# A change to a kernel

A Trainium2 kernel in raw Bass. Each change is traced through the code before it is run; then its result is given, and at the end why.

## The inputs

From the reference program:

~~~python
kernel_name = 'mk_adj_resnorm_d1_adj_512_ba9077'
_drawn_inputs = setup_inputs
def setup_inputs(seed: int = 0):
    np.random.seed(seed)
    _w = jnp.asarray
    def _rec_inputs():
        import jax
        import jax.numpy as jnp
        _gk = jax.random.key(seed)
        x = 7.22e-05 + 1 * jax.random.normal(jax.random.fold_in(_gk, 1), (128, 64, 512), jnp.float32)
        _a = jax.random.bernoulli(jax.random.fold_in(_gk, 2), 0.125, (64, 64))
        _a = jnp.logical_or(_a, jnp.swapaxes(_a, -1, -2))
        _a = jnp.logical_or(_a, jnp.eye(64, dtype=bool))
        adj = _a.astype(jnp.int32)
        return x, adj
    x, adj = _rec_inputs()
    def _L0_gnn_setup():
        import jax, jax.numpy as jnp
        import numpy as np
        LEAKY_ALPHA = 0.01
        NEG_INF = -1000000000.0
        LN_EPS = 1e-05
        def _gat_heads(x, adj, W, a):
            O = W.shape[-1]
            Wh = jnp.einsum('bnf,hfo->bhno', x, W)
            f1 = jnp.einsum('bhno,ho->bhn', Wh, a[:, :O])
            f2 = jnp.einsum('bhno,ho->bhn', Wh, a[:, O:])
            e = f1[:, :, :, None] + f2[:, :, None, :]
            e = jnp.where(e > 0, e, LEAKY_ALPHA * e)
            e = jnp.where(adj[None, None] > 0, e, NEG_INF)
            attn = jax.nn.softmax(e, axis=-1)
            return jnp.einsum('bhnm,bhmo->bhno', attn, Wh)
        key = jax.random.key(seed)
        ks = jax.random.split(key, 10)
        B, N, F_in, F_hid, H, F_out, D_ff = (8, 2048, 512, 512, 4, 512, 512)
        s = 0.05
        return {'enc_inputs': jax.random.normal(ks[0], (B, N, F_in), jnp.float32), 'adj': jax.random.randint(ks[1], (N, N), 0, 2, jnp.int32), 'W_heads': jax.random.normal(ks[2], (H, F_in, F_hid), jnp.float32) * s, 'a_heads': jax.random.normal(ks[3], (H, 2 * F_hid), jnp.float32) * s, 'W_out': jax.random.normal(ks[4], (H * F_hid, F_out), jnp.float32) * s, 'a_out': jax.random.normal(ks[5], (2 * F_out,), jnp.float32) * s, 'w1': jax.random.normal(ks[6], (F_out, D_ff), jnp.float32) * s, 'b1': jnp.zeros((D_ff,), jnp.float32), 'w2': jax.random.normal(ks[7], (D_ff, F_out), jnp.float32) * s, 'b2': jnp.zeros((F_out,), jnp.float32), 'ln_gamma': jnp.ones((F_out,), jnp.float32), 'ln_beta': jnp.zeros((F_out,), jnp.float32)}
    _L0_gnn_all = _L0_gnn_setup()
    _L0_gnn_in = {k: v for k, v in _L0_gnn_all.items() if k in ('W_heads', 'a_heads', 'W_out', 'a_out', 'w1', 'b1', 'w2', 'b2', 'ln_gamma', 'ln_beta', )}
    del _L0_gnn_all
    return {
        "x": x,
        "adj": adj,
        "L0_gnn_W_heads": _L0_gnn_in["W_heads"],
        "L0_gnn_a_heads": _L0_gnn_in["a_heads"],
        "L0_gnn_W_out": _L0_gnn_in["W_out"],
        "L0_gnn_a_out": _L0_gnn_in["a_out"],
        "L0_gnn_w1": _L0_gnn_in["w1"],
        "L0_gnn_b1": _L0_gnn_in["b1"],
        "L0_gnn_w2": _L0_gnn_in["w2"],
        "L0_gnn_b2": _L0_gnn_in["b2"],
        "L0_gnn_ln_gamma": _L0_gnn_in["ln_gamma"],
        "L0_gnn_ln_beta": _L0_gnn_in["ln_beta"],
    }
def setup_inputs(seed=0):
    import zlib
    import numpy as np
    out = dict(_drawn_inputs(seed))
    spreads = {'L0_gnn_b1': (0.0, 0.1),
     'L0_gnn_b2': (0.0, 0.1),
     'L0_gnn_ln_gamma': (1.0, 0.2),
     'L0_gnn_ln_beta': (0.0, 0.1)}
    factors = {}
    for name, (base, spread) in spreads.items():
        noise = np.random.default_rng([zlib.crc32(name.encode()), seed]).standard_normal(out[name].shape)
        drawn = base * np.exp(spread * noise) if base else spread * noise
        out[name] = jnp.asarray(drawn.astype(out[name].dtype))
    for name, factor in factors.items():
        out[name] = (out[name] * factor).astype(out[name].dtype)
    return out
~~~

## The kernel

This version passes the check below. Parts that the changes do not touch are left out, as marked.

~~~python
# ... lines 1 to 6 stand in the diff
    ALU, ACT = mybir.AluOpType, mybir.ActivationFunctionType
    AX = mybir.AxisListType.X
    P = 128
    N = adj.shape[0]
    NH, F, O = w_heads.shape
    FT = F // P
    OT = O // P
    CB = 4
    CP = CB // 2
    T = CB * N
    CHUNKS = x.shape[0] // T
    TILES = NH * OT
    GQ = FT * CP
# ... lines 20 to 23 left out
    DT = w1.shape[1] // P
    EPS = 1e-5
    x_v = x.rearrange("(a p) f -> p a f", p=P)
    mid_v = mid.rearrange("(a p) f -> p a f", p=P)
    assert w1.shape == (O, DT * P) and w2.shape == (DT * P, F) and DT == FT and O == F
    assert CB == NH and 2 * N == P and T == 256 and F == 512 and O == 512 and CHUNKS % 2 == 0 and CHUNKS > 4
    with ExitStack() as ctx:
        def sb(name, shape, dt=F32):
            return ctx.enter_context(nc.sbuf_tensor(name, shape, dt))
        def sem(name):
            return ctx.enter_context(nc.semaphore(name))
# ... lines 35 to 40 stand in the diff
            with nc.sbuf_tensor("w1_raw", [P, FT, DT * P], F32) as w1_raw, \
                    nc.sbuf_tensor("w2_raw", [P, DT, F], F32) as w2_raw:
                pass
            w1_lo, w2_lo = sb_ff("w1_lo", [P, FT, DT * P], F32R), sb_ff("w2_lo", [P, DT, F], F32R)
            hid_hi, hid_lo = sb_ff("hid_hi", [P, DT, T], F32R), sb_ff("hid_lo", [P, DT, T], F32R)
            x_again = sb_ff("x_again", [P, 2, CP, F])
            ob = sb_ff("ob", [P, CP, F])
            xb = sb_ff("xb", [P, CP, F])
            y, z, res = sb_ff("y", [P, CP, F]), sb_ff("z", [P, CP, F]), sb_ff("res", [P, CP, F])
            sb_ff("unused_wo", [P, 6, F])
            w1_hi, w2_hi = sb_ff("w1_hi", [P, FT, DT * P], F32R), sb_ff("w2_hi", [P, DT, F], F32R)
            b2_row, gamma_row, beta_row = (sb_ff("b2_row", [P, F]), sb_ff("gamma_row", [P, F]),
                                           sb_ff("beta_row", [P, F]))
            hid = sb_ff("hid", [P, 2, T])
            sb_ff("unused_wh", [P, 4, F])
            o_in = sb_ff("o_in", [P, 2, CP, F])
            ot_hi, ot_lo = sb_ff("ot_hi", [P, FT, T], F32R), sb_ff("ot_lo", [P, FT, T], F32R)
        wh_lo = sb("wh_lo", [P, NH, FT, O], F32R)
        wo_lo = sb("wo_lo", [P, TILES, O], F32R)
        wh_hi = sb("wh_hi", [P, NH, FT, O], F32R)
        x_split = sb("x_split", [P, CB, F], F32R)
        attn_t_hi = sb("attn_t_hi", [P, CP, NH, P], F32R)
        attn_t_lo = sb("attn_t_lo", [P, CP, NH, P], F32R)
        wo_hi = sb("wo_hi", [P, TILES, O], F32R)
        u = sb("u", [P, FT, 2 * NH])
        a_row = sb("a_row", [P, 2, O])
        x_dup = sb("x_dup", [P, F])
# ... lines 68 to 73 stand in the diff
        h_hi = sb("h_hi", [P, RING, T], F32R)
        h_lo = sb("h_lo", [P, RING, T], F32R)
        logits = sb("logits", [P, CP, 2 * NH])
        logits2 = sb("logits2", [P, 2, CP])
        attn2 = sb("attn2", [P, CP, N])
# ... lines 79 to 81 left out
        t_hi = sb("t_hi", [P, O], F32R)
        t_lo = sb("t_lo", [P, O], F32R)
        o_buf = sb("o_buf", [P, O])
        row_max = sb("row_max", [P, CP * NH])
        row_sum = sb("row_sum", [P, CP * NH])
        row_inv = sb("row_inv", [P, CP * NH])
# ... lines 88 to 96 left out
        ident = sb("ident", [P, P])
        same_batch = sb("same_batch", [P, P], F32R)
        node_ident = sb("node_ident", [P, N])
        with nc.sbuf_tensor("adj_i", [P, N], mybir.dt.int32) as adj_i:
            pass
        limit = sb("limit", [P, N])
        def bank(name):
            return ctx.enter_context(nc.psum_tensor(name, [P, 512], F32))
        t_ps = [[bank(f"t_ps{k}{p}") for p in range(CP)] for k in range(2)]
# ... lines 106 to 119 stand in the diff
        logits_ps, logits_sb = sem("logits_ps"), sem("logits_sb")
        diag_done, spread_ps, scores_done, exps_done = (
            sem("diag_done"), sem("spread_ps"), sem("scores_done"), sem("exps_done"))
        attn_done, attn_t_ps, attn_t_hi_done, attn_t_lo_done = (
            sem("attn_done"), sem("attn_t_ps"), sem("attn_t_hi_done"), sem("attn_t_lo_done"))
        front_step = sem("front_step")
        g_ps, g_hi_done, g_lo_done = sem("g_ps"), sem("g_hi_done"), sem("g_lo_done")
        h_ps_done, h_exp, h_min, h_elu, h_hi_done, h_lo_done, t_done = (
            sem("h_ps_done"), sem("h_exp"), sem("h_min"), sem("h_elu"), sem("h_hi_done"), sem("h_lo_done"),
            sem("t_done"))
        logits2_done, diag2_done, spread2_ps, scores2_done, exps2_done, attn2_done = (
            sem("logits2_done"), sem("diag2_done"), sem("spread2_ps"), sem("scores2_done"), sem("exps2_done"),
            sem("attn2_done"))
        attn2_t_ps, attn2_t_hi_done, attn2_t_lo_done = (
            sem("attn2_t_ps"), sem("attn2_t_hi_done"), sem("attn2_t_lo_done"))
        t_hi_done, t_lo_done, o_ps, o_exp, o_min, o_elu = (
            sem("t_hi_done"), sem("t_lo_done"), sem("o_ps"), sem("o_exp"), sem("o_min"), sem("o_elu"))
        tail_step = sem("tail_step")
        w_in, row_in, o_load, x_load, store = (
            sem("w_in"), sem("row_in"), [sem(f"o_load{k}") for k in range(2)],
            [sem(f"x_load{k}") for k in range(2)], [sem(f"store{p}") for p in range(CP)])
        w_hi_done, w_lo_done = sem("w_hi_done"), sem("w_lo_done")
        ot_ps_done, ot_hi_done, ot_lo_done = sem("ot_ps_done"), sem("ot_hi_done"), sem("ot_lo_done")
        hid_ps_done, hid_done, hid_hi_done, hid_lo_done = (
            sem("hid_ps_done"), sem("hid_done"), sem("hid_hi_done"), sem("hid_lo_done"))
        y_ps_done, ob_done, xb_done = sem("y_ps_done"), sem("ob_done"), sem("xb_done")
        y_done, mean_done, std_done, z_done = sem("y_done"), sem("mean_done"), sem("std_done"), sem("z_done")
        mean2_done, std2_done, res_done, eps_done = (
            sem("mean2_done"), sem("std2_done"), sem("res_done"), sem("eps_done"))
        stats_done, inv_done = [sem(f"stats_done{k}") for k in range(2)], [sem(f"inv_done{k}") for k in range(2)]
        scaled, aggr_turn = sem("scaled"), sem("aggr_turn")
        block = ctx.enter_context(nc.Block())
        f2_hi, f2_lo = (s[:, :].rearrange("p (a h) -> p a h", a=CP) for s in (row_max, row_sum))
        attn_flat = attn[:, :, :, :, :].rearrange("p d a h n -> p (d a h n)")
# ... lines 154 to 160 stand in the diff
        attn_t_from = lambda e: x_ps[0][both_halves[e], :].rearrange("p (k n) -> p k n", n=P)
        def after(eng, what, count):
            if not isinstance(count, int) or count > 0:
                eng.wait_ge(what, count)
# ... lines 165 to 167 left out
        def chunks(eng, iteration):
            iteration(0, 0, first=True, last=False)
            iteration(1, 1, first=False, last=False)
            with eng.Fori(1, CHUNKS // 2 - 1, 1) as i:
                iteration(i * 2, 0, first=False, last=False)
                iteration(i * 2 + 1, 1, first=False, last=False)
            iteration(CHUNKS - 2, 0, first=False, last=False)
            iteration(CHUNKS - 1, 1, first=False, last=True)
        @block.sync
        def _(sp):
            for half in range(2):
                sp.dma_start(adj_i[half * N:(half + 1) * N, :], adj).then_inc(adj_in, 16)
            def load_wo(k):
                part = slice(k * HALF, (k + 1) * HALF)
# ... lines 182 to 188 stand in the diff
            def load_x_t(c, p):
                if p == 0:
                    after(sp, attn_t_ps, c)
                sp.dma_start(attn_flat[:, p * F:(p + 1) * F], x_t[bass.ts(c * CP + p, P), :])\
                    .then_inc(x_t_in, 16)
            def front(c):
                for p in range(CP):
                    load_x_t(c, p)
                for b in range(CB):
                    load_x(c, b)
            def tail(c):
                for p in range(CP):
                    sp.wait_ge(o_elu, c * CP + p + 1)
                    sp.dma_start(mid[bass.ts(c * CP + p, P), :], o_buf[:, :]).then_inc(mid_out, 16)
            def iteration(c, par, first, last):
                if not last:
                    front(c + 1)
                if last:
                    sp.wait_ge(g_ps, CHUNKS * GQ)
                    load_o(0, 0)
                    load_o(1, 1)
                    sp.wait_ge(h_ps_done, LAST * TILES + 2 * OT)
                    sp.dma_start(w1_raw[:, :, :], w1.rearrange("(a p) d -> p a d", p=P)).then_inc(w_in, 16)
                    sp.dma_start(w2_raw[:, :, :], w2.rearrange("(a p) f -> p a f", p=P)).then_inc(w_in, 16)
                if not first:
                    tail(c - 1)
            def load_o(c, par):
                after(sp, ot_ps_done, (c - 1) * CP)
                after(sp, ob_done, (c - 1) * CP)
                sp.wait_ge(mid_out, (c + 1) * CP * 16)
                sp.dma_start(o_in[:, par, :, :], mid_v[:, bass.ds(c * CP, CP), :]).then_inc(o_load[par], 16)
            def load_x_again(c, par):
                after(sp, xb_done, (c - 1) * CP)
                sp.dma_start(x_again[:, par, :, :], x_v[:, bass.ds(c * CP, CP), :]).then_inc(x_load[par], 16)
            def save(c):
                for p in range(CP):
                    sp.wait_ge(res_done, c * CP + p + 1)
                    sp.dma_start(out[bass.ts(c * CP + p, P), :], res[:, p, :]).then_inc(store[p], 16)
            def ff_iteration(c, par, first, last):
                if not last and not first:
                    load_o(c + 1, 1 - par)
                    load_x_again(c + 1, 1 - par)
                if isinstance(c, int) and c == 1:
                    tail(LAST)
# ... lines 233 to 257 stand in the diff
                sp.dma_start(to[:, :], row.partition_broadcast(P)).then_inc(row_in, 16)
            load_x_again(0, 0)
            load_x_again(1, 1)
            chunks(sp, ff_iteration)
            save(LAST)
            for p in range(CP):
                sp.wait_ge(store[p], 16 * CHUNKS)
        @block.tensor
        def _(pe):
            mm, transpose = nc.tensor.matmul, nc.tensor.transpose
            def logits_of(c):
                pe.wait_ge(x_t_in, (c + 1) * CP * 16)
                after(pe, g_lo_done, c * GQ - 1)
                for p in range(CP):
                    for ft in range(FT):
                        last = mm(x_ps[0][:, p * 2 * NH:(p + 1) * 2 * NH],
                                  attn_flat[:, p * F + ft * P:p * F + (ft + 1) * P], u[:, ft, :],
                                  start=ft == 0, stop=ft == FT - 1)
                last.then_inc(logits_ps, 1)
            def spread(c):
                pe.wait_ge(diag_done, (c + 1) * 2)
                for k in range(2):
                    last = mm(x_ps[0][:, :], same_batch[:, :], diag[:, k, :, :, :].rearrange("p a h n -> p (a h n)"),
                              start=k == 0, stop=k == 1)
                last.then_inc(spread_ps, 1)
            def transpose_attn(c):
                pe.wait_ge(attn_done, c + 1)
                for p in range(CP):
                    for g in range(NH // 2):
                        k = p * NH // 2 + g
                        last = transpose(x_ps[0][:, k * P:(k + 1) * P], two_heads[:, p, g, :], ident[:, :])
                last.then_inc(attn_t_ps, 1)
            def gather(c, q):
                ft, p = q // CP, q % CP
                if q == 0:
                    pe.wait_ge(attn_t_lo_done, c * 2 + 2)
                    pe.wait_ge(x_lo_done, (c + 1) * CB)
                if q < 2:
                    after(pe, h_elu, c * TILES - 1 + q)
                elif q == 3:
                    after(pe, o_elu, (c - 1) * CP)
                elif q > 3:
                    pe.wait_ge(g_lo_done, c * GQ + q - 3)
                for b in range(2):
                    to = g_banks[q % 4][:, b * T:(b + 1) * T]
                    xb = x_split[:, 2 * p + b, ft * P:(ft + 1) * P]
                    mm(to, xb, attn_t_hi[:, p, :, b * N:(b + 1) * N], start=True, stop=False)
                    last = mm(to, xb, attn_t_lo[:, p, :, b * N:(b + 1) * N], start=False, stop=True)
                last.then_inc(g_ps, 1)
            def head(c, v):
                h, ot = v // OT, v % OT
                after(pe, h_elu, c * TILES + v - 1)
                to = h_ps[v % 2][:, 0:T]
                if v == 1:
                    pe.wait_ge(g_lo_done, (c + 1) * GQ)
                for ft in range(FT):
                    if v == 0:
                        pe.wait_ge(g_lo_done, c * GQ + max((ft + 1) * CP, 5))
                    w_hi = wh_hi[:, h, ft, ot * P:(ot + 1) * P]
                    w_lo = wh_lo[:, h, ft, ot * P:(ot + 1) * P]
                    mm(to, w_hi, g_hi[:, h, ft, :], start=ft == 0, stop=False)
# ... lines 319 to 334 left out
            def spread2(c, in_loop):
                pe.wait_ge(diag2_done, c + 1)
                if in_loop:
                    pe.wait_ge(g_lo_done, (c + 2) * GQ)
# ... lines 339 to 347 left out
            def attend2(c, p):
# ... lines 349 to 356 left out
                mm(to, attn2_t_lo[:, p, :], t_hi[:, :], start=False, stop=True).then_inc(o_ps, 1)
            def iteration(c, par, first, last):
# ... lines 359 to 365 left out
                for v in range(TILES):
                    if first and v % OT == 0:
                        pe.wait_ge(wh_lo_done, FT * (v // OT + 1))
# ... lines 369 to 387 left out
            def transpose_o(c, par, turn, p):
                if p == 0:
                    pe.wait_ge(o_load[par], turn * 16)
                after(pe, ot_lo_done, c * CP + p)
                for ft in range(FT):
                    last = transpose(ot_ps[:, ft * P:(ft + 1) * P], o_in[:, par, p, ft * P:(ft + 1) * P],
                                     ident[:, :])
                last.then_inc(ot_ps_done, 1)
            def hidden(c, dt):
                if dt == 0:
                    pe.wait_ge(ot_lo_done, (c + 1) * CP)
                after(pe, hid_done, c * DT + dt - 1)
                to = hid_ps[dt % 2][:, 0:T]
                for ft in range(FT):
                    a, b = (w[:, ft, dt * P:(dt + 1) * P] for w in (w1_hi, w1_lo))
                    mm(to, a, ot_hi[:, ft, :], start=ft == 0, stop=False)
                    mm(to, a, ot_lo[:, ft, :], start=False, stop=False)
                    end = mm(to, b, ot_hi[:, ft, :], start=False, stop=ft == FT - 1)
                end.then_inc(hid_ps_done, 1)
            def result(c, p):
                after(pe, y_done, (c - 1) * CP + p + 1)
                if first_of(c):
                    pe.wait_ge(t_lo_done, LAST * CP)
                for dt in range(DT):
# ... lines 412 to 415 left out
                    mm(to, a, w2_hi[:, dt, :], start=dt == 0, stop=False)
                    mm(to, a, w2_lo[:, dt, :], start=False, stop=False)
                    end = mm(to, b, w2_hi[:, dt, :], start=False, stop=dt == DT - 1)
                end.then_inc(y_ps_done, 1)
            def ff_iteration(c, par, last, next_turn):
# ... lines 421 to 428 left out
                    hidden(c, dt)
                for p in range(CP):
                    if zeroth and p == 1:
                        transpose_attn2(LAST)
# ... lines 433 to 440 stand in the diff
            chunks(pe, iteration)
            for v in range(TILES - LAG, TILES):
                add_out(LAST, LAST % 2, v)
                if v - (TILES - LAG) < CP:
                    transpose_o(0, 0, 1, v - (TILES - LAG))
            pe.wait_ge(w_lo_done, 2 * FT)
# ... lines 447 to 455 left out
        def _(act):
            copy, exp = ACT.Copy, ACT.Exp
            def g_round(c, q):
                ft, p = q // CP, q % CP
                if q == 0:
                    after(act, h_ps_done, c * TILES)
                act.wait_ge(g_ps, c * GQ + q + 1)
                to = g_hi[:, :, ft, p * P:(p + 1) * P].rearrange("p h (b n) -> p b h n", b=2)
# ... lines 464 to 472 stand in the diff
                act.activation(scores_g, scores_g, exp).then_inc(exps_done, 1)
            def attn_t_round(c, e):
                act.wait_ge(attn_t_ps, c + 1)
                after(act, g_ps, c * GQ)
                for to in both_halves:
                    last = act.activation(attn_t_of(attn_t_hi, to, e), attn_t_from(e), copy)
# ... lines 479 to 482 left out
            def attn2_t_round(c):
                act.wait_ge(attn2_t_ps, c + 1)
                after(act, o_ps, c * CP)
                act.activation(attn2_t_hi[:, :, :].rearrange("p a n -> p (a n)"), x_ps[1][:, 0:CP * P], copy)\
                    .then_inc(attn2_t_hi_done, 1)
            def t_round(c, par, p):
                if p == 0:
                    act.wait_ge(t_done, (c + 1) * TILES)
                after(act, o_ps, c * CP + p)
                act.activation(t_hi[:, :], t_ps[par][p][:, :], copy).then_inc(t_hi_done, 1)
            def out_exp(c, p):
                act.wait_ge(o_ps, c * CP + p + 1)
# ... lines 495 to 500 stand in the diff
                for v in range(TILES):
                    act.wait_ge(h_ps_done, c * TILES + v + 1)
# ... lines 503 to 508 stand in the diff
                            act.wait_ge(logits2_done, c)
                            t_round(c - 1, 1 - par, 0)
                        if v == 5:
                            exps2(c - 1)
# ... lines 513 to 519 left out
                    if not last:
                        if v in (1, 4, 7, 10):
                            x_round(c + 1, v // 3)
# ... lines 523 to 526 left out
                    elif v >= TILES - FT:
                        weights_round(v - (TILES - FT))
                    act.wait_ge(h_elu, c * TILES + v + 1)
                    after(act, t_done, c * TILES + v - LAG)
                    act.activation(h_hi[:, v % RING, :], h_full[:, v % 2, :], copy).then_inc(h_hi_done, 1)
            def weights_round(ft):
                act.wait_ge(w_in, 32)
                act.activation(w1_hi[:, ft, :], w1_raw[:, ft, :], copy).then_inc(w_hi_done, 1)
                act.activation(w2_hi[:, ft, :], w2_raw[:, ft, :], copy).then_inc(w_hi_done, 1)
            def ot_round(c, p):
                act.wait_ge(ot_ps_done, c * CP + p + 1)
                after(act, hid_ps_done, c * DT)
                act.activation(ot_hi[:, :, p * P:(p + 1) * P],
                               ot_ps[:, :].rearrange("p (f n) -> p f n", f=FT), copy).then_inc(ot_hi_done, 1)
# ... lines 541 to 543 left out
            def ff_iteration(c, par, first, last):
# ... lines 545 to 548 left out
                for dt in range(DT):
                    if dt == 2:
                        if second:
                            out_exp(LAST, 1)
                        if not first:
                            deviation(c - 1, 0, mean_done, std_done)
                    act.wait_ge(hid_ps_done, c * DT + dt + 1)
                    after(act, hid_lo_done, c * DT + dt - 1)
# ... lines 557 to 559 left out
                    if dt == 0:
                        after(act, y_ps_done, c * CP)
                    act.activation(hid_hi[:, dt, :], hid[:, dt % 2, :], copy).then_inc(hid_hi_done, 1)
                if first:
# ... lines 564 to 566 left out
                if first:
                    attn2_t_round(LAST)
                    t_round(LAST, LAST % 2, 0)
                else:
                    deviation(c - 1, 1, mean2_done, std2_done)
                if not last:
                    ot_round(c + 1, 1)
# ... lines 574 to 585 stand in the diff
            for p in range(CP):
                ot_round(0, p)
            act.wait_ge(row_in, 64)
            act.wait_ge(eps_done, 1)
# ... lines 590 to 593 left out
        def _(dve):
            tt, ts, stt = nc.vector.tensor_tensor, nc.vector.tensor_scalar, nc.vector.scalar_tensor_tensor
            def logits_out(c):
                dve.wait_ge(logits_ps, c + 1)
                after(dve, diag_done, c * 2)
                nc.vector.tensor_copy(logits[:, :, :].rearrange("p a k -> p (a k)"),
                                      x_ps[0][:, 0:CP * 2 * NH]).then_inc(f2_step, 1)
                f2 = logits[:, :, NH:2 * NH]
# ... lines 602 to 604 left out
                tt(f2_lo, f2, f2_hi, ALU.subtract).then_inc(logits_sb, 1)
            def raw_scores(c):
                dve.wait_ge(spread_ps, c + 1)
                dve.wait_ge(logits_sb, c + 1)
                spread_view = x_ps[0][:, :].rearrange("p (a h n) -> p a h n", a=CP, h=NH)
                f1 = logits[:, :, 0:NH].unsqueeze(3).to_broadcast([P, CP, NH, N])
                tt(attn[:, 0, :, :, :], spread_view, f1, ALU.add).then_inc(front_step, 1)
            def leaky(c):
                dve.wait_ge(front_step, c * 6 + 1)
                stt(scores_g, scores_g, ALPHA, scores_g, ALU.mult, ALU.max).then_inc(front_step, 1)
            def masked(c):
                dve.wait_ge(front_step, c * 6 + 2)
                tt(scores_g, scores_g, limit[:, :].unsqueeze(1).to_broadcast([P, CP * NH, N]), ALU.min)\
# ... lines 618 to 621 left out
            def below_highest(c):
                dve.wait_ge(front_step, c * 6 + 4)
                tt(scores_g, scores_g, row_max[:, :].unsqueeze(2).to_broadcast([P, CP * NH, N]), ALU.subtract)\
# ... lines 625 to 631 left out
            def sums_of(c):
                dve.wait_ge(exps_done, c + 1)
                nc.vector.tensor_reduce(row_sum[:, :], scores_g, AX, ALU.add).then_inc(front_step, 1)
                dve.wait_ge(front_step, c * 6 + 5)
                nc.vector.reciprocal(row_inv[:, :], row_sum[:, :]).then_inc(front_step, 1)
            def softmaxed(c):
                dve.wait_ge(front_step, c * 6 + 6)
                inv = row_inv[:, :].unsqueeze(2).to_broadcast([P, CP * NH, N])
                tt(scores_g, scores_g, inv, ALU.mult).then_inc(attn_done, 1)
# ... lines 641 to 649 left out
            def g_rest(c, q):
                ft, p = q // CP, q % CP
                dve.wait_ge(g_hi_done, c * GQ + q + 1)
                hi, lo = (s[:, :, ft, p * P:(p + 1) * P].rearrange("p h (b n) -> p b h n", b=2)
                          for s in (g_hi, g_lo))
                tt(lo, g_banks[q % 4][:, :].rearrange("p (b h n) -> p b h n", b=2, h=NH), hi.bitcast(F32),
                   ALU.subtract).then_inc(g_lo_done, 1)
            def logits2_of(c, par, p):
# ... lines 658 to 663 left out
                for k in (2 * p, 2 * p + 1):
# ... lines 665 to 668 left out
                    nc.vector.tensor_tensor_reduce(
                        out=o_buf[:, :], in0=t_ps[par][p][:, :], in1=a_row[:, j, :], scale=1.0, scalar=0.0,
                        op0=ALU.mult, op1=ALU.add, accum_out=logits2[:, j, p:p + 1]).then_inc(done, by)
            def scores2(c):
# ... lines 673 to 676 left out
                tt(sc, x_ps[1][:, 0:P].rearrange("p (a n) -> p a n", a=CP),
                   logits2[:, 0, :].unsqueeze(2).to_broadcast([P, CP, N]), ALU.add).then_inc(tail_step, 1)
                dve.wait_ge(tail_step, base + 1)
                stt(flat, flat, ALPHA, flat, ALU.mult, ALU.max).then_inc(tail_step, 1)
                dve.wait_ge(tail_step, base + 2)
                tt(sc, sc, limit[:, :].unsqueeze(1).to_broadcast([P, CP, N]), ALU.min).then_inc(tail_step, 1)
# ... lines 683 to 687 left out
            def normalise2(c):
                base = c * (2 * CP - 1 + 6) + 2 * CP - 1 + 4
                dve.wait_ge(exps2_done, c + 1)
                nc.vector.tensor_reduce(row_sum2[:, :], attn2[:, :, :], AX, ALU.add).then_inc(tail_step, 1)
# ... lines 692 to 699 left out
            def attn2_t_rest(c):
                dve.wait_ge(attn2_t_hi_done, c + 1)
                hi, lo = (s[:, :, :].rearrange("p a n -> p (a n)") for s in (attn2_t_hi, attn2_t_lo))
                tt(lo, x_ps[1][:, 0:CP * P], hi.bitcast(F32), ALU.subtract).then_inc(attn2_t_lo_done, 1)
# ... lines 704 to 707 left out
            def out_elu(c, p):
                dve.wait_ge(o_exp, c * CP + p + 1)
                ts(o_buf[:, :], o_buf[:, :], 1.0, -1.0, ALU.min, ALU.add).then_inc(o_min, 1)
                dve.wait_ge(o_min, c * CP + p + 1)
                tt(o_buf[:, :], x_ps[1][:, :], o_buf[:, :], ALU.max).then_inc(o_elu, 1)
            def iteration(c, par, first, last):
                for q in range(GQ):
                    g_rest(c, q)
                for v in range(TILES):
                    dve.wait_ge(h_exp, c * TILES + v + 1)
                    full = h_full[:, v % 2, :]
                    ts(full, full, 1.0, -1.0, ALU.min, ALU.add).then_inc(h_min, 1)
                    dve.wait_ge(h_min, c * TILES + v + 1)
                    tt(full, h_ps[v % 2][:, 0:T], full, ALU.max).then_inc(h_elu, 1)
# ... lines 722 to 761 left out
            def weights_rest(ft):
                for k, (raw, hi, lo) in enumerate(((w1_raw, w1_hi, w1_lo), (w2_raw, w2_hi, w2_lo))):
                    dve.wait_ge(w_hi_done, 2 * ft + k + 1)
                    tt(lo[:, ft, :], raw[:, ft, :], hi[:, ft, :].bitcast(F32), ALU.subtract).then_inc(w_lo_done, 1)
            def ot_rest(c, p):
                dve.wait_ge(ot_hi_done, c * CP + p + 1)
                hi, lo = (s[:, :, p * P:(p + 1) * P] for s in (ot_hi, ot_lo))
                tt(lo, ot_ps[:, :].rearrange("p (f n) -> p f n", f=FT), hi.bitcast(F32), ALU.subtract)\
# ... lines 770 to 782 left out
            def norms(c, rest1, rest2):
                for p in range(CP):
                    dve.wait_ge(y_ps_done, c * CP + p + 1)
                    dve.wait_ge(ob_done, c * CP + p + 1)
                    tt(y[:, p, :], y_ps[p][:, :], ob[:, p, :], ALU.add).then_inc(y_done, 1)
# ... lines 788 to 793 left out
                for p in range(CP):
                    dve.wait_ge(mean_done, c * CP + p + 1)
                    stt(z[:, p, :], y[:, p, :], moments[:, 0, p, 0:1], gamma_row[:, :], ALU.subtract,
                        ALU.mult).then_inc(scaled, 1)
# ... lines 798 to 800 left out
                for p in range(CP):
                    dve.wait_ge(xb_done, c * CP + p + 1)
                    dve.wait_ge(scaled, c * CP + p + 1)
                    stt(z[:, p, :], z[:, p, :], inv_std[:, 0, p:p + 1], xb[:, p, :], ALU.mult, ALU.add)\
# ... lines 805 to 809 left out
                for p in range(CP):
                    after(dve, store[p], c * 16)
                    dve.wait_ge(mean2_done, c * CP + p + 1)
                    ts(res[:, p, :], z[:, p, :], moments[:, 1, p, 0:1], inv_std[:, 1, p:p + 1],
                       ALU.subtract, ALU.mult).then_inc(res_done, 1)
            def ff_iteration(c, par, first, last):
                if first:
# ... lines 817 to 823 left out
            dve.wait_ge(adj_in, 32)
            ts(limit[:, :], adj_i[:, :], 0.0, OPEN, ALU.is_gt, ALU.mult).then_inc(limit_done, 1)
            dve.wait_ge(limit_done, 1)
            ts(limit[:, :], limit[:, :], MASKED, None, ALU.add).then_inc(limit_done, 1)
# ... lines 828 to 844 stand in the diff
            attn_t_rest(0, 1)
            nc.vector.memset(eps[:, :], EPS).then_inc(eps_done, 1)
            chunks(dve, iteration)
            for p in range(CP):
# ... lines 849 to 855 left out
        def _(pool):
            tt = nc.gpsimd.tensor_tensor
            def x_rest(c, b):
                n = c * CB + b
                pool.wait_ge(x_hi_done, n + 1)
                rest = x_split[N:P, b, :]
                tt(rest, x_dup[N:P, :], rest.bitcast(F32), ALU.subtract).then_inc(x_lo_done, 1)
                pool.wait_ge(x_lo_done, n + 1)
            def diagonal(c):
                pool.wait_ge(logits_sb, c + 1)
                pool.wait_ge(logits_ps, c + 1)
                for k, part in enumerate((f2_hi, f2_lo)):
                    tt(diag[:, k, :, :, :], part.unsqueeze(3).to_broadcast([P, CP, NH, N]),
                       node_ident[:, :].unsqueeze(1).unsqueeze(1).to_broadcast([P, CP, NH, N]), ALU.mult)\
                        .then_inc(diag_done, 1)
            def diagonal2(c):
                pool.wait_ge(logits2_done, c + 1)
# ... lines 873 to 888 stand in the diff
            def sums(c, par, turn):
                for p in range(CP):
                    n = c * CP + p
                    pool.wait_ge(o_load[par], turn * 16)
                    after(pool, y_done, n - CP + 1)
                    tt(ob[:, p, :], o_in[:, par, p, :], b2_row[:, :], ALU.add).then_inc(ob_done, 1)
                    pool.wait_ge(x_load[par], turn * 16)
                    after(pool, z_done, n - CP + 1)
                    tt(xb[:, p, :], x_again[:, par, p, :], beta_row[:, :], ALU.add).then_inc(xb_done, 1)
            def ff_iteration(c, par, turn):
                for dt in range(DT):
                    pool.wait_ge(hid_hi_done, c * DT + dt + 1)
                    after(pool, y_ps_done, c * CP)
                    tt(hid_lo[:, dt, :], hid[:, dt % 2, :], hid_hi[:, dt, :].bitcast(F32), ALU.subtract)\
# ... lines 903 to 908 left out
            nc.gpsimd.memset(ident[:, :], 0.0).then_inc(const_step, 1)
            pool.wait_ge(const_step, 2)
            nc.gpsimd.memset(in_batch[0:N, 0:N], 1.0).then_inc(const_step, 1)
            pool.wait_ge(const_step, 3)
            nc.gpsimd.memset(in_batch[N:P, N:P], 1.0).then_inc(const_step, 1)
            pool.wait_ge(const_step, 4)
            tt(same_batch[:, :], in_batch, in_batch, ALU.mult).then_inc(const_step, 1)
            nc.gpsimd.affine_select(out=ident[:, :], in_=ident[:, :], compare_op=ALU.not_equal, fill=1.0,
                                    base=0, pattern=[[-1, P]], channel_multiplier=1)\
                .then_inc(const_step, 1)
# ... lines 919 to 936 stand in the diff
            ff_iteration(0, 0, 1)
            ff_iteration(1, 1, 1)
            with pool.Fori(1, CHUNKS // 2 - 1, 1) as i:
                ff_iteration(i * 2, 0, i + 1)
# ... lines 941 to 947 stand in the diff
    from concourse.bass_utils import run_bass_kernel_spmd as run
    a = {k.removeprefix("L0_gnn_"): np.asarray(v) for k, v in inputs.items()}
# ... lines 950 to 957 stand in the diff
    }
    arrays = {f"in_{k}": np.ascontiguousarray(v) for k, v in arrays.items()}
    nc = bacc.Bacc("TRN2", target_bir_lowering=False, num_devices=1)
    args = [nc.dram_tensor(f"in_{k}", arrays[f"in_{k}"].shape, mybir.dt.from_np(arrays[f"in_{k}"].dtype),
                           kind="ExternalInput").ap() for k in _INS]
    mid = nc.dram_tensor("mid", x.shape, mybir.dt.float32, kind="Internal").ap()
    out = nc.dram_tensor("out", x.shape, mybir.dt.float32, kind="ExternalOutput").ap()
    build(nc, *args, mid, out)
    r = run(nc, [arrays], core_ids=[0])
    return r.results[0]["out"].reshape(batches, nodes, features)
~~~

## The check

Each version is built for the chip and then run in the instruction-level simulator with its race detector on. The run must end, and the outputs must be finite and agree with the reference within bounds. A version can fail by a data race, a semaphore race, a deadlock, NaN or inf, wrong values, a read of memory that it has not written, or a refusal by the build. The simulator fills memory that was never written with NaN and refuses most reads of bytes that still belong to an earlier tile.

## Change 1, to the kernel above

~~~diff
--- before.py
+++ after.py
@@ -1,6 +1,6 @@
 from contextlib import ExitStack
 import numpy as np
-def build(nc, x, x_t, adj, w_heads, a_heads, w_out, a_out, w1, b1, w2, b2, gamma, beta, mid, out):
+def build(nc, x, x_t, adj, w_heads, w_heads_t, a_heads, w_out, a_out, w1, b1, w2, b2, gamma, beta, mid, out):
     import concourse.bass as bass
     from concourse import mybir
     F32, F32R = mybir.dt.float32, mybir.dt.float32r
@@ -35,6 +35,9 @@
         with nc.sbuf_tensor("wh_raw", [P, NH, FT, O], F32) as wh_raw, \
                 nc.sbuf_tensor("wo_raw", [P, TILES, O], F32) as wo_raw:
             pass
+        with nc.sbuf_tensor("below_wt", [P, NH, FT, O], F32), \
+                nc.sbuf_tensor("wt_raw", [P, NH, OT, F], F32) as wt_raw:
+            pass
         with ExitStack() as feed_forward:
             def sb_ff(name, shape, dt=F32):
                 return feed_forward.enter_context(nc.sbuf_tensor(name, shape, dt))
@@ -68,6 +71,10 @@
         with nc.sbuf_tensor("diag", [P, 2, CP, NH, N], F32R) as diag:
             pass
         attn = sb("attn", [P, 2, CP, NH, N])
+        with nc.sbuf_tensor("x_first", [P, CB, F], F32) as x_first, \
+                nc.sbuf_tensor("a_cols", [P, NH, OT, 2 * NH], F32) as a_cols, \
+                nc.sbuf_tensor("u_rows", [P, F], F32) as u_rows:
+            pass
         g_hi = sb("g_hi", [P, NH, FT, T], F32R)
         g_lo = sb("g_lo", [P, NH, FT, T], F32R)
         h_full = sb("h_full", [P, 2, T])
@@ -106,14 +113,17 @@
         h_ps = [bank(f"h_ps{k}") for k in range(2)]
         x_ps = [bank(f"x_ps{k}") for k in range(2)]
         g_banks = h_ps + x_ps
+        u_rows_ps, u_ps = t_ps[0]
         ot_ps, hid_ps, y_ps = x_ps[0], h_ps, t_ps[CHUNKS % 2]
         adj_in, a_row_in = sem("adj_in"), sem("a_row_in")
-        a_heads_in = [sem(f"a_heads_in{h}") for h in range(NH)]
+        a_cols_in, x_first_in = sem("a_cols_in"), sem("x_first_in")
+        wt_in = [sem(f"wt_in{h}") for h in range(NH)]
         wh_in = [sem(f"wh_in{h}") for h in range(NH)]
         wo_in = [sem(f"wo_in{k}") for k in range(2)]
         x_in, x_t_in, mid_out = sem("x_in"), sem("x_t_in"), sem("mid_out")
         const_step, const_done, limit_done = sem("const_step"), sem("const_done"), sem("limit_done")
-        wh_hi_done, wh_lo_done, u_done = sem("wh_hi_done"), sem("wh_lo_done"), sem("u_done")
+        wh_hi_done, wh_lo_done = sem("wh_hi_done"), sem("wh_lo_done")
+        folded, u_rows_done, u_ps_done, u_done = sem("folded"), sem("u_rows_done"), sem("u_ps_done"), sem("u_done")
         wo_hi_done, wo_lo_done = sem("wo_hi_done"), sem("wo_lo_done")
         x_hi_done, x_lo_done = sem("x_hi_done"), sem("x_lo_done")
         f2_step = sem("f2_step")
@@ -154,7 +164,6 @@
         scores_g = attn[:, 0, :, :, :].rearrange("p a h n -> p (a h) n")
         two_heads = attn[:, 0, :, :, :].rearrange("p a (g e) n -> p a g (e n)", e=2)
         HALF = TILES // 2
-        a_all = wo_raw[:, HALF:HALF + 2 * NH, :]
         HEAD_TILES = NH * FT
         both_halves = (slice(0, N), slice(N, P))
         attn_t_of = lambda s, to, e: s[to, :, :, :].rearrange("p a (g e) n -> p e (a g) n", e=2)[:, e, :, :]
@@ -182,7 +191,7 @@
                 sp.dma_start(wo_raw[:, part, :], w_out.rearrange("(v p) o -> p v o", p=P)[:, part, :])\
                     .then_inc(wo_in[k], 16)
             def load_x(c, b):
-                after(sp, x_lo_done, c * CB + b)
+                sp.wait_ge(x_lo_done, c * CB + b)
                 for half in range(2):
                     sp.dma_start(x_dup[half * N:(half + 1) * N, :],
                                  x[bass.ts(c * CB + b, N), :]).then_inc(x_in, 16)
@@ -233,25 +242,26 @@
                 if not first:
                     save(c - 1)
             def load_head(h):
-                sp.dma_start(a_all[:, 2 * h:2 * h + 2, :].rearrange("p k o -> p (k o)"),
-                             a_heads[h:h + 1, :].partition_broadcast(P)).then_inc(a_heads_in[h], 16)
                 sp.dma_start(wh_raw[:, h, :, :], w_heads[h].rearrange("(a p) o -> p a o", p=P))\
                     .then_inc(wh_in[h], 16)
-            load_head(0)
-            load_x(0, 0)
-            load_head(1)
-            load_head(2)
-            for p in range(CP):
-                load_x_t(0, p)
-            load_head(3)
-            for b in range(1, CB):
-                load_x(0, b)
-            load_wo(0)
+            sp.dma_start(a_cols[:, :, :, :].rearrange("p h a j -> p (h a j)"), a_heads).then_inc(a_cols_in, 16)
+            for h in range(NH):
+                sp.dma_start(wt_raw[:, h, :, :], w_heads_t[h].rearrange("(a p) f -> p a f", p=P))\
+                    .then_inc(wt_in[h], 16)
+                if h == 0:
+                    for p in range(CP):
+                        load_x_t(0, p)
+            for half in range(2):
+                sp.dma_start(x_first[half * N:(half + 1) * N, :, :],
+                             x[0:CB * N, :].rearrange("(b n) f -> n b f", n=N)).then_inc(x_first_in, 16)
+            for h in range(NH):
+                load_head(h)
+            sp.wait_ge(folded, 1)
+            for k in range(2):
+                load_wo(k)
             sp.dma_start(a_row[:, :, :].rearrange("p a o -> p (a o)"),
                          a_out[0:1, :].partition_broadcast(P)).then_inc(a_row_in, 16)
             sp.dma_start(b1_col[:, :], b1).then_inc(row_in, 16)
-            sp.wait_ge(u_done, 2 * HEAD_TILES)
-            load_wo(1)
             chunks(sp, iteration)
             sp.wait_ge(h_ps_done, LAYERS_TILES)
             for to, row in ((b2_row, b2), (gamma_row, gamma), (beta_row, beta)):
@@ -433,8 +443,20 @@
                     if not last:
                         transpose_o(c + 1, 1 - par, next_turn, p)
                     result(c, p)
-            pe.wait_ge(u_done, 2 * HEAD_TILES)
+            pe.wait_ge(a_cols_in, 16)
+            for h in range(NH):
+                pe.wait_ge(wt_in[h], 16)
+                for ot in range(OT):
+                    last = mm(u_rows_ps[0:2 * NH, :], a_cols[:, h, ot, :], wt_raw[:, h, ot, :],
+                              start=h == 0 and ot == 0, stop=h == NH - 1 and ot == OT - 1)
+            last.then_inc(folded, 1)
             pe.wait_ge(const_done, 1)
+            pe.wait_ge(u_rows_done, 1)
+            for ft in range(FT):
+                last = transpose(u_ps[:, ft * 2 * NH:(ft + 1) * 2 * NH], u_rows[0:2 * NH, ft * P:(ft + 1) * P],
+                                 ident[0:2 * NH, 0:2 * NH])
+            last.then_inc(u_ps_done, 1)
+            pe.wait_ge(u_done, 1)
             logits_of(0)
             spread(0)
             transpose_attn(0)
@@ -464,9 +486,9 @@
                 act.activation(to, g_banks[q % 4][:, :].rearrange("p (b h n) -> p b h n", b=2, h=NH), copy)\
                     .then_inc(g_hi_done, 1)
             def x_round(c, b):
-                act.wait_ge(x_in, (c * CB + b + 1) * 32)
+                act.wait_ge(x_in, (c * CB + b + 1 - CB) * 32)
                 if b == 0:
-                    after(act, g_ps, c * GQ)
+                    act.wait_ge(g_ps, c * GQ)
                 act.activation(x_split[:, b, :], x_dup[:, :], copy).then_inc(x_hi_done, 1)
             def exps(c):
                 act.wait_ge(scores_done, c + 1)
@@ -495,6 +517,10 @@
                 act.wait_ge(logits2_done, c + 1)
                 after(act, mid_out, (c * CP + p) * 16)
                 act.activation(o_buf[:, :], x_ps[1][:, :], exp).then_inc(o_exp, 1)
+            def head_round(i):
+                h, ft = i // FT, i % FT
+                act.wait_ge(wh_in[h], 16)
+                act.activation(wh_hi[:, h, ft, :], wh_raw[:, h, ft, :], copy).then_inc(wh_hi_done, 1)
             def iteration(c, par, first, last):
                 for q in range(GQ):
                     g_round(c, q)
@@ -503,6 +529,8 @@
                     after(act, h_lo_done, c * TILES + v - 1)
                     act.activation(h_full[:, v % 2, :], h_ps[v % 2][:, 0:T], exp).then_inc(h_exp, 1)
                     if first:
+                        if v < FT:
+                            head_round(3 * FT + v)
                         wo_round(v)
                     else:
                         if v == 2:
@@ -574,12 +602,14 @@
             def wo_round(k):
                 act.wait_ge(wo_in[k // HALF], 16)
                 act.activation(wo_hi[:, k, :], wo_raw[:, k, :], copy).then_inc(wo_hi_done, 1)
-            for h in range(NH):
-                act.wait_ge(wh_in[h], 16)
-                for ft in range(FT):
-                    act.activation(wh_hi[:, h, ft, :], wh_raw[:, h, ft, :], copy).then_inc(wh_hi_done, 1)
-                x_round(0, h)
+            act.wait_ge(x_first_in, 32)
+            for b in range(CB):
+                act.activation(x_split[:, b, :], x_first[:, b, :], copy).then_inc(x_hi_done, 1)
+            for i in range(2 * FT):
+                head_round(i)
             exps(0)
+            for i in range(2 * FT, 3 * FT):
+                head_round(i)
             attn_t_round(0, 0)
             attn_t_round(0, 1)
             chunks(act, iteration)
@@ -828,17 +858,15 @@
             dve.wait_ge(limit_done, 2)
             dve.wait_ge(const_done, 1)
             nc.vector.memset(attn2_bd[:, :, :], 0.0)
-            for i in range(HEAD_TILES):
-                h, ft = i // FT, i % FT
-                dve.wait_ge(wh_in[h], 16)
-                dve.wait_ge(a_heads_in[h], 16)
-                for j in range(2):
-                    after(dve, u_done, 2 * i + j - 1)
-                    nc.vector.tensor_tensor_reduce(
-                        out=h_ps[j][:, :], in0=wh_raw[:, h, ft, :], in1=a_all[:, 2 * h + j, :], scale=1.0, scalar=0.0,
-                        op0=ALU.mult, op1=ALU.add, accum_out=u[:, ft, j * NH + h:j * NH + h + 1])\
-                        .then_inc(u_done, 1)
+            dve.wait_ge(folded, 1)
+            nc.vector.tensor_copy(u_rows[0:2 * NH, :], u_rows_ps[0:2 * NH, :]).then_inc(u_rows_done, 1)
+            dve.wait_ge(u_ps_done, 1)
+            nc.vector.tensor_copy(u[:, :, :].rearrange("p f k -> p (f k)"), u_ps[:, 0:FT * 2 * NH]).then_inc(u_done, 1)
             logits_out(0)
+            for b in range(CB):
+                dve.wait_ge(x_hi_done, b + 1)
+                rest = x_split[N:P, b, :]
+                tt(rest, x_first[N:P, b, :], rest.bitcast(F32), ALU.subtract).then_inc(x_lo_done, 1)
             scores(0)
             normalise(0)
             attn_t_rest(0, 0)
@@ -873,16 +901,25 @@
                 after(pool, attn2_done, c)
                 tt(attn2[:, :, :], logits2[:, 1, :].unsqueeze(2).to_broadcast([P, CP, N]),
                    node_ident[:, :].unsqueeze(1).to_broadcast([P, CP, N]), ALU.mult).then_inc(diag2_done, 1)
+            def head_rest(i):
+                h, ft = i // FT, i % FT
+                pool.wait_ge(wh_hi_done, i + 1)
+                tt(wh_lo[:, h, ft, :], wh_raw[:, h, ft, :], wh_hi[:, h, ft, :].bitcast(F32), ALU.subtract)\
+                    .then_inc(wh_lo_done, 1)
             def iteration(c, par, first, last):
                 for v in range(TILES):
                     pool.wait_ge(h_hi_done, c * TILES + v + 1)
                     tt(h_lo[:, v % RING, :], h_full[:, v % 2, :], h_hi[:, v % RING, :].bitcast(F32),
                        ALU.subtract).then_inc(h_lo_done, 1)
+                    if first and v < 2 * FT:
+                        head_rest(2 * FT + v)
                     if v == 1 and not first:
                         diagonal2(c - 1)
                     if not last:
                         if v in (2, 5, 8, 11):
                             pool.wait_ge(h_lo_done, c * TILES + v + 1)
+                            if first:
+                                pool.wait_ge(wh_lo_done, min(2 * FT + v + 1, HEAD_TILES))
                             x_rest(c + 1, v // 3)
                         if v == 3:
                             diagonal(c + 1)
@@ -919,18 +956,9 @@
             pool.wait_ge(const_step, 6)
             tt(node_ident[:, :], ident[:, 0:N], ident[:, N:P], ALU.add).then_inc(const_done, 1)
             pool.wait_ge(const_done, 1)
-            for i in range(HEAD_TILES):
-                h, ft = i // FT, i % FT
-                pool.wait_ge(wh_hi_done, i + 1)
-                pool.wait_ge(u_done, 2 * (i + 1))
-                tt(wh_lo[:, h, ft, :], wh_raw[:, h, ft, :], wh_hi[:, h, ft, :].bitcast(F32), ALU.subtract)\
-                    .then_inc(wh_lo_done, 1)
-                if i == HEAD_TILES - FT - 1:
-                    diagonal(0)
-                    pool.wait_ge(diag_done, 2)
-                if ft == FT - 1:
-                    pool.wait_ge(wh_lo_done, i + 1)
-                    x_rest(0, h)
+            diagonal(0)
+            for i in range(2 * FT):
+                head_rest(i)
             chunks(pool, iteration)
             pool.wait_ge(t_done, LAYERS_TILES)
             pool.wait_ge(row_in, 64)
@@ -941,7 +969,7 @@
                 ff_iteration(i * 2 + 1, 1, i + 1)
             ff_iteration(CHUNKS - 2, 0, CHUNKS // 2)
             ff_iteration(LAST, 1, CHUNKS // 2)
-_INS = ["x", "x_t", "adj", "w_heads", "a_heads", "w_out", "a_out", "w1", "b1", "w2", "b2", "gamma", "beta"]
+_INS = ["x", "x_t", "adj", "w_heads", "w_heads_t", "a_heads", "w_out", "a_out", "w1", "b1", "w2", "b2", "gamma", "beta"]
 def kernel(**inputs):
     import concourse.bacc as bacc
     from concourse import mybir
@@ -950,8 +978,14 @@
     batches, nodes, features = a["x"].shape
     x = a["x"].reshape(batches * nodes, features)
     x_t = x.reshape(-1, 128, features // 128, 128).transpose(0, 3, 2, 1).reshape(-1, features)
+    heads = a["a_heads"].shape[0]
+    a_parts = a["a_heads"].reshape(heads, 2, -1, 128)
+    a_cols = np.zeros((128, heads, a_parts.shape[2], 2, heads), a_parts.dtype)
+    for h in range(heads):
+        a_cols[:, h, :, :, h] = a_parts[h].transpose(2, 1, 0)
     arrays = {
-        "x": x, "x_t": x_t, "adj": a["adj"], "w_heads": a["W_heads"], "a_heads": a["a_heads"],
+        "x": x, "x_t": x_t, "adj": a["adj"], "w_heads": a["W_heads"],
+        "w_heads_t": a["W_heads"].transpose(0, 2, 1), "a_heads": a_cols.reshape(128, -1),
         "w_out": a["W_out"], "a_out": a["a_out"].reshape(1, -1), "w1": a["w1"],
         "b1": a["b1"].reshape(-1, 128).T, "w2": a["w2"], "b2": a["b2"].reshape(1, -1),
         "gamma": a["ln_gamma"].reshape(1, -1), "beta": a["ln_beta"].reshape(1, -1),
~~~

### Trace

1. Hunks in order.
- Signature, `_INS`, host: new input `w_heads_t`; `a_heads` becomes a [128,128] column layout `a_cols`.
- SBUF: `below_wt`, `wt_raw` in a scope closed at once; `x_first`, `a_cols`, `u_rows` in another, before `g_hi`.
- PSUM: `u_rows_ps, u_ps = t_ps[0]`. New semaphores `a_cols_in`, `x_first_in`, `wt_in`, `folded`, `u_rows_done`, `u_ps_done`.
- SP: `a_all` removed; `load_x` waits unconditionally; new prologue; `load_wo` behind `folded`.
- PE: 16 fold matmuls, 4 transposes.
- ACT: `x_round` count shifted by `CB`; `head_round`; prologue reordered.
- DVE: reduce loop replaced by two copies; chunk-0 `x_lo` moved here.
- Pool: `head_rest`; prologue loop removed, with its waits on `u_done`, `diag_done`, `wh_lo_done`.

2. Overlay map, bytes per partition, taking a closed scope's space as reused by the next allocation, which the `unused_*` padding points to. `wh_raw` 0–32 KiB, `wo_raw` 32–64 KiB. `below_wt` 0–32, so `wt_raw` lies on 32–64, over `wo_raw` and `wo_lo`. `x_first` is 8192 bytes, `a_cols` 512, `u_rows` 2048: 10752 in all, inside `g_hi` (4·4·256·4 = 16384). Nothing grows.

3. Does `load_wo` overwrite `wt_raw` while PE reads it? `sp.wait_ge(folded, 1)` precedes both loads, and `folded` sits on the last fold matmul. The Trainium skill, "TensorE: Matmul & The Clock Gate", states that matmuls start and end in program order, so all 16 are done. `wo_lo` is written after `wo_in`, later still.

4. Does `g_round(0, 0)` write `g_hi` over live prologue data? It waits `g_ps ≥ 1`, and `gather(0, 0)` waits `x_lo_done ≥ 4`. DVE raises each count after `x_hi_done ≥ b+1`, so ACT's and DVE's reads of `x_first` are finished. `a_cols` and `u_rows` are read by PE instructions ahead of the gather. Ordered through `g_ps`.

5. Values of the fold. `a_cols[p,h,ot,j,h] = a_heads[h, j·O + ot·128 + p]`, zero for other heads, so column k = j·4+h, which is the old `u[:, ft, j*NH+h]` index. The matmul gives out[k,f] = Σ a[h,j,o]·W[h,f,o], output [8,512], one bank, `start` only at h=0, ot=0. Both operands are fp32 in SBUF, as in `logits_of`. Each transpose takes [8,128] to [128,8] with `ident[0:8,0:8]` after `const_done`; columns ft·8+k match `"p f k -> p (f k)"`. These four transposes do not accumulate onto each other's columns. `u_rows` is read only on the eight partitions written.

6. PSUM order. `u_rows_ps`: PE, `folded`, DVE read, `u_rows_done`. `u_ps`: PE, `u_ps_done`, DVE read, `u_done`, which PE awaits before `logits_of(0)`. Later use of `t_ps[0]` by PE therefore follows both reads.

7. `x` counts. ACT makes `x_hi_done` 1–4 from `x_first` after `x_first_in ≥ 32`, both halves. `load_x(1,0)` waits `x_lo_done ≥ 4`, then adds 32 to `x_in`; `x_round(1,0)` waits (4+0+1−4)·32 = 32. Middle: `x_round(5,2)` waits 19·32, the 19th load. Last: (31,3) waits 124·32, and chunks 1–31 give 124 loads. Each load waits for the previous `x_rest`, so `x_in` cannot be filled early. Can DVE and Pool both raise `x_lo_done` together? Pool's first increment needs `x_hi_done ≥ 5`, hence `x_in ≥ 32`, hence `x_lo_done ≥ 4`: DVE's four come first.

8. Head counts. ACT: i = 0–7, `exps(0)`, 8–11, then 12–15 at v = 0–3. Pool: 0–7 in the prologue, 8+v for v = 0–7. PE waits `wh_lo_done ≥ 4, 8, 12, 16` at v = 0, 4, 8, 12. Is there a cycle? `head_rest(8+v)` follows `h_hi_done ≥ v+1`; 12 is reached at v=3, 16 at v=7, before PE needs them at 8 and 12. `head_rest(12)` at v=4 needs `wh_hi_done ≥ 13`, given at ACT's v=0. `diagonal(0)` needs `logits_sb`, whose chain (`wt_in`, `folded`, `u_done`, `x_t_in`) needs only `const_done` from Pool. DVE's `x_hi_done` waits are met by ACT's first four copies. No deadlock. `wh_lo` overlays `wh_raw` slice by slice, after `wh_hi_done ≥ i+1`; DVE no longer reads `wh_raw`, so the dropped `u_done` wait guarded nothing that remains there.

9. `diag` is a closed scope allocated straight after `x_dup`'s neighbours and directly before `attn`, same shape, so it aliases `attn`. `load_x_t(0,p)` writes `attn_flat`, PE reads it, and `diagonal(0)` waits `logits_ps ≥ 1` before writing. That order survives the move.

10. Pool neighbours. The Trainium skill, "GPSIMD Engine Reference", warns that consecutive Pool instructions are no barrier between cores. Does a new neighbour read across partitions? `head_rest` reads `wh_raw` and `wh_hi`, written by DMA and ACT, on all 128 partitions, each core its own. `wh_in[h]` reaches Pool through ACT's wait and `wh_hi_done`. `diagonal` touches `diag`, `row_max`, `row_sum`, `node_ident`; `pool.wait_ge(const_done, 1)` stays. The drains before the 64-partition `x_rest` are kept: at v=2 `wh_lo_done ≥ 11` equals 8+3 issued, v=5 gives 14, v=8 and 11 give 16. `diagonal(1)` at v=3 precedes `x_rest` at v=5, which waits for `h_lo_done ≥ 6`, a later Pool instruction, as before.

11. DVE neighbours. The new subtraction has both SBUF inputs at partition 64, so it is not the two-quadrant case that the Trainium skill, "VectorE: DVE Perf Modes", names for hangs and build refusal. It writes the float32r `x_split` from fp32 inputs, an fp32 ALU result in SBUF. It rewrites ACT's bytes after `x_hi_done`. The removed loop carried waits on `wh_in` and `a_heads_in`; DVE reads neither buffer now. The memset of `attn2_bd` has no increment; its reader lines are left out. DVE still waits on its own later increments (`front_step`) before any tail work.

12. ACT overlays. `wh_hi` follows `wh_lo` and `wo_lo` at 64–96 KiB and shares bytes only with feed-forward buffers. Those are first written in the last iteration or after it, behind `g_ps` and `h_ps_done` counts of chunk 31, far after `head_round(15)`. `wo_round(v)` waits `wo_in`, issued before `chunks(sp, iteration)`. `a_row_in` and `row_in` counts are unchanged. The dropped reduce also wrote `h_ps`; gathers open with `start=True`, so nothing relied on it.

13. Weighing. No printed line shows a race, a cycle or a wrong index. The riskiest new access is the load of `wo_raw` over `wt_raw`, closed by `sp.wait_ge(folded, 1)`; next is `g_hi` over `x_first`, closed by `pe.wait_ge(x_lo_done, (c + 1) * CB)`. Remaining doubt lies with the build's acceptance of the eight-partition transpose, on which the Trainium skill does not say more. The forecast is a pass.

Verdict before the run: it passes the check (chance of passing: 77 in 100).

### Result

The version passed the check. It also gave the right result on a Trainium2 chip.

## Why change 1 passed

A near version failed with a data race:

~~~text
RaceCondition: Serialization hazard (Pool instruction with Q7 core 4 reading SBUF partitions 64-79 then Pool instruction with Q7 core 0 reading SBUF partitions 64-79): the earlier instruction is Pool instruction #28 and engine Pool is only synchronized with Pool instructions through #27 when the current instruction issues; two Q7 cores both reading, or both writing, the same 16 SBUF partitions at the same time can corrupt data and hang the Pool engine (seen on trn2 hardware). Make the Pool engine wait for the earlier instruction's completion before it issues the current one.
Earlier instruction:
[cut]
~~~

From that version to this one:

~~~diff
--- before.py
+++ after.py
@@ -919,4 +919,6 @@
                         if v in (2, 5, 8, 11):
                             pool.wait_ge(h_lo_done, c * TILES + v + 1)
+                            if first:
+                                pool.wait_ge(wh_lo_done, min(2 * FT + v + 1, HEAD_TILES))
                             x_rest(c + 1, v // 3)
                         if v == 3:
~~~

The weakest place is Pool's first iteration. The change puts `head_rest(2 * FT + v)` between the `h_lo` subtraction and `x_rest`. The older `pool.wait_ge(h_lo_done, c * TILES + v + 1)` covers Pool's instructions only through the one before `head_rest`; it sufficed in the earlier kernel because that subtraction came directly before `x_rest`.

`head_rest` reads all 128 partitions from start 0, so core 4 serves 64-79. `x_rest` starts at `N:P`, partition 64, so core 0 serves 64-79, cores being counted from the operand's start partition. The message gives the rule: two Q7 cores both reading, or both writing, the same 16 partitions at once can corrupt data and hang Pool, so the earlier instruction must complete first.

`pool.wait_ge(wh_lo_done, min(2 * FT + v + 1, HEAD_TILES))` closes it. At v = 2 it asks for 11 and at v = 5 for 14, exactly the `head_rest` calls issued; at v = 8 and 11 it asks for 16, all of them.

The near version lacks these two lines. Its message has Pool synchronized through #27, with #28 open: likely the `h_lo` write and `head_rest(10)` at v = 2, with `x_rest(1, 0)` as the current instruction. The message does not name them. A chip run of the near version: not run.

The trace in hindsight. Step 10 decided it: it counted 11, 14, 16, 16 against the `head_rest` calls issued. It argued from the skill page's write-then-read warning; the message's rule is two cores reading the same partitions.

False in step 10: "The drains ... are kept"; only the `h_lo_done` wait is kept, and the `wh_lo_done` wait in `iteration` is added by this change. Step 13 ranked the two overlays as the riskiest accesses and left out this wait, the one whose absence made the near version fail.

Steps 2, 9 and 12 rested on inferred reuse of closed scopes, step 11 on left-out readers of `attn2_bd`. The build and the chip run settle the eight-partition transpose doubt.

To carry over. When a Pool instruction is inserted just before a Pool instruction whose operands start at a partition other than 0, check that a wait covers the completion of the inserted instruction itself, with the count worked out per trip, since different Q7 cores then serve the same 16 partitions.
